# A change to a kernel

A Trainium2 kernel in raw Bass for eight cores. Each change is traced through the code before it is run; then its result is given, and at the end why.

## The inputs

From the reference program:

~~~python
kernel_name = 'mk_hybrid_d2_jaxref_1024_d737d4'
~~~

The reference program's inputs, by name, type and shape, before any split over the cores:

~~~text
L0_attn_a_x: float32 [8, 2048, 1024]
L0_attn_a_W_qkv: float32 [3072, 1024]
L0_attn_a_W_out: float32 [1024, 1024]
L0_attn_a_b_out: float32 [1024]
L0_attn_b_W_q: float32 [1024, 1024]
L0_attn_b_W_k: float32 [1024, 1024]
L0_attn_b_W_v: float32 [1024, 1024]
L0_attn_b_W_o: float32 [1024, 1024]
L0_attn_b_k_lod1: float32 [64, 2048]
L0_attn_b_v_lod1: float32 [64, 2048]
L0_attn_b_k_lod2: float32 [64, 2048]
L0_attn_b_v_lod2: float32 [64, 2048]
L0_ffn_w12: float32 [8, 2048, 1024]
L0_ffn_w3: float32 [8, 1024, 1024]
L0_ffn_shared_w1: float32 [4096, 1024]
L0_ffn_shared_w2: float32 [4096, 1024]
L0_ffn_shared_w3: float32 [1024, 4096]
L0_ffn_router_w: float32 [8, 1024]
L0_ffn_expert_bias: float32 [8]
L1_attn_a_W_DQ: float32 [1024, 32]
L1_attn_a_b_DQ: float32 [32]
L1_attn_a_W_UQ: float32 [32, 1024]
L1_attn_a_b_UQ: float32 [1024]
L1_attn_a_W_DKV: float32 [1024, 32]
L1_attn_a_b_DKV: float32 [32]
L1_attn_a_W_UK: float32 [32, 1024]
L1_attn_a_b_UK: float32 [1024]
L1_attn_a_W_UV: float32 [32, 1024]
L1_attn_a_b_UV: float32 [1024]
L1_attn_a_W_QR: float32 [32, 256]
L1_attn_a_b_QR: float32 [256]
L1_attn_a_W_KR: float32 [1024, 32]
L1_attn_a_b_KR: float32 [32]
L1_attn_a_W_O: float32 [1024, 1024]
L1_attn_a_b_O: float32 [1024]
L1_attn_b_Wq_w: float32 [1024, 1024]
L1_attn_b_Wq_b: float32 [1024]
L1_attn_b_Wk_w: float32 [1024, 1024]
L1_attn_b_Wk_b: float32 [1024]
L1_attn_b_Wv_w: float32 [1024, 1024]
L1_attn_b_Wv_b: float32 [1024]
L1_attn_b_Wo_w: float32 [1024, 1024]
L1_attn_b_Wo_b: float32 [1024]
L1_ffn_ln_gamma: float32 [1024]
L1_ffn_ln_beta: float32 [1024]
L1_ffn_mu: float32 [1024, 16, 16]
L1_ffn_scale: float32 [1]
L1_ffn_w1: float32 [16, 1024, 256]
L1_ffn_b1: float32 [16, 256]
L1_ffn_w2: float32 [16, 256, 1024]
L1_ffn_b2: float32 [16, 1024]
~~~

## The kernel

This version passes the check below. Parts that the changes do not touch are left out, as marked.

~~~python
import numpy as np
import ml_dtypes
from contextlib import ExitStack, contextmanager
import concourse.bass as bass
import concourse.mybir as mybir
from concourse.bass_utils import run_bass_kernel_spmd
F32 = mybir.dt.float32
BF16 = mybir.dt.bfloat16
AF = mybir.ActivationFunctionType
ALU = mybir.AluOpType
AX = mybir.AxisListType
BF = ml_dtypes.bfloat16
D = 1024
N = 2048
NT = N // 128
DC = D // 128
# ... lines 17 to 40 left out
        for half in range(2):
# ... lines 42 to 145 left out
class P:
# ... lines 147 to 160 left out
    def put(self, eng, fn, inc, wait):
        w = []
        for it in wait:
            if it is None:
                continue
            self.sem(it[0])
            if self.passed[eng].get(it[0], 0) >= it[1]:
                continue
            self.passed[eng][it[0]] = it[1]
            w = [x for x in w if x[0] != it[0]] + [it]
        tok = None
        if inc:
            self.sem(inc)
            self.cnt[inc] += 16 if inc.startswith("D") else 1
            tok = (inc, self.cnt[inc])
        self.q[eng].append((fn, inc, w))
        return tok
    def mm(self, fn, wait=(), inc=True):
        return self.put("tensor", fn, "pe" if inc else None, wait)
    def ve(self, fn, wait=()):
        return self.put("vector", fn, "dve", wait)
    def sc(self, fn, wait=()):
        return self.put("scalar", fn, "act", wait)
    def po(self, fn, wait=()):
        return self.put("gpsimd", fn, "gp", wait)
    def _emit(self, eng, fn, inc, wait):
# ... lines 187 to 192 left out
        return self.put(eng, fn, inc, w + list(wait or []))
# ... lines 194 to 203 left out
    def dwait(self, tok, eng=None):
# ... lines 205 to 207 left out
    def mmgroup(self, entries):
        last = None
        nn = len(entries)
        for i, (fn, w) in enumerate(entries):
            last = self.t(lambda e, fn=fn, i=i: fn(e, i == 0, i == nn - 1), wait=w)
# ... lines 213 to 215 left out
        tok = None
# ... lines 217 to 220 left out
    def bar(self, engines=("tensor", "vector", "scalar", "gpsimd")):
        waits = [(s, cc) for s, cc in self.cnt.items() if cc > 0]
        for en in engines:
            self.put(en, None, None, waits)
# ... lines 225 to 228 left out
    def flush(self, blk):
        for en in ENGINES:
# ... lines 231 to 233 left out
            def runner(e, items=items):
                for fn, inc, waits in items:
                    ahead = waits if fn is None else waits[:-1]
# ... lines 237 to 258 left out
def _sbt(nc, name, shape, dt):
    _UNIQ[0] += 1
    return nc.sbuf_tensor(f"{name}_{_UNIQ[0]}", shape, dt)
def _pst(nc, name, shape, dt):
    _UNIQ[0] += 1
    return nc.psum_tensor(f"{name}_{_UNIQ[0]}", shape, dt)
def make_ctx(nc, es, p, W, io_names):
    c = Ctx()
    c.nc, c.es, c.p, c.W = nc, es, p, W
    c.hbm = {}
    for name, arr in W.items():
        dt = BF16 if arr.dtype == BF else F32
        c.hbm[name] = nc.dram_tensor(name, list(arr.shape), dt, kind="ExternalInput").ap()
    for name, shape, kind in io_names:
        c.hbm[name] = nc.dram_tensor(name, shape, F32, kind=kind).ap()
    sb = lambda nm, sh, dt=F32: es.enter_context(_sbt(nc, "S_" + nm, sh, dt))
    c.sb = sb
    c.xT = [sb(f"xT{i}", [128, N]) for i in range(DC)]
    c.yT = [sb(f"yT{i}", [128, N], BF16) for i in range(DC)]
    c.ident = sb("ident", [128, 128], BF16)
# ... lines 279 to 285 stand in the diff
    c.epscol = sb("epscol", [128, 1])
    return c
def load_consts(c):
    p = c.p
    p.v(lambda e: e.memset(c.epscol[:], 1e-5))
    p.v(lambda e: e.memset(c.ones_bf[:], 1.0))
    tok = p.dma(lambda e: e.dma_start(
        out=c.tri[:], in_=c.hbm["mask_step"][:, STEP_OFF:STEP_OFF + 128]))
    for nm, dst in (("ident_bf", c.ident), ("ones_col_bf", c.ones_col_bf),
                    ("ones_row_bf", c.ones_row_bf)):
        tok = p.dma(lambda e, nm=nm, dst=dst: e.dma_start(out=dst[:], in_=c.hbm[nm]))
# ... lines 297 to 301 left out
        self.free = []
def ln_bufs(c, E, double=False):
    L = Ctx()
    L.xb = [E(_sbt(c.nc, f"nxb{i}", [128, 512], BF16)) for i in range(4)]
    L.sq = [E(_sbt(c.nc, f"nsq{i}", [128, 512], BF16)) for i in range(4)]
# ... lines 307 to 323 left out
def ln_stats(c, L, nb, bsum, bsq, xtok):
    p = c.p
    sl = slice(512 * nb, 512 * (nb + 1))
    for i in range(DC):
# ... lines 328 to 331 left out
        sq = p.sc(lambda e, r=r, i=i: e.activation(L.sq[r][:], c.xT[i][:, sl], AF.Square),
# ... lines 333 to 339 left out
        last = (L.xbfree[r], L.sqfree[r])
# ... lines 341 to 346 left out
    bsum.free = [mean]
    bsq.free = [var]
# ... lines 349 to 359 left out
def ln_norm(c, L, nb, stats, ytok, gcol=None, bcol=None, gtok=()):
    p = c.p
    mean, rs = stats
    sl = slice(512 * nb, 512 * (nb + 1))
# ... lines 364 to 382 left out
def load_wide(c, name, dst, col0, cols, sem, wait=()):
    src = c.hbm[name].rearrange("(i p) c -> p i c", p=128)
    tok = None
    for h in range(2):
        tok = c.p.put("gpsimd", lambda e, h=h: e.dma_start(
            out=dst[:, 4 * h:4 * h + 4, :], in_=src[:, 4 * h:4 * h + 4, col0:col0 + cols]),
            sem, wait)
    return tok
def emit_attn(c, cfg):
# ... lines 392 to 394 left out
    with scope(c) as ses:
        E = ses.enter_context
        vt = E(_sbt(nc, "avt", [128, NT, 1024], BF16))
        kt_ = [E(_sbt(nc, f"akt{i}", [128, N], BF16)) for i in range(2)]
        wqk = [[E(_sbt(nc, f"awqk{i}{j}", [128, DC, 128], BF16)) for j in range(2)]
               for i in range(2)]
# ... lines 401 to 403 left out
        nb_mx = E(_sbt(nc, "anbm", [128, 8], F32))
        nb_t = E(_sbt(nc, "anbt", [128, 8], F32))
        nbias = [E(_sbt(nc, f"anb{i}", [128, 1], F32)) for i in range(2)]
        qa = [E(_sbt(nc, f"aqa{i}", [128, N], BF16)) for i in range(4)]
        ps = E(_pst(nc, "aps", [128, 8 * 512], F32))
        bank = [Bank(ps[:, 512 * i:512 * (i + 1)]) for i in range(8)]
# ... lines 410 to 416 left out
        w_t = {}
        def load_qk(pr, wait=()):
            w_t[pr] = [load_wide(c, cfg["w" + k], wqk[pr % 2][j], cfg[k + "off"] + 128 * pr,
                                 128, f"Dw{k}{pr % 2}", wait) for j, k in enumerate("qk")]
# ... lines 421 to 423 left out
        for j, nm in enumerate(("bq_col", "bk_col", "bout_col")):
# ... lines 425 to 429 left out
        ytok = {}
        v_t = {}
        qk_t = {}
        rot = [0]
        proj_banks = [bank[i] for i in (0, 1, 2, 3)]
        def nxt(banks):
            rot[0] += 1
            return banks[rot[0] % len(banks)]
        def v_tile(nt, b, h):
            yt = ytok[nt // 4]
            tok = p.group([lambda e, st, sp, i=i: e.matmul(
                b.ap, c.yT[i][:, 128 * nt:128 * (nt + 1)],
                wvo[:, i, 512 * h:512 * h + 512], start=st, stop=sp) for i in range(DC)],
                b.free + [yt[-1], wv_t[h]])
            dst = vt[:, nt, 512 * h:512 * h + 512]
            if bv[0] is None:
                ev = p.ve(lambda e: e.tensor_copy(dst, b.ap), [tok])
            else:
                ev = p.ve(lambda e: e.tensor_tensor(
                    dst, b.ap, bv[0][:, 512 * h:512 * h + 512], ALU.add), [tok, bv[1]])
            b.free = [ev]
            v_t[nt] = ev
            return tok
        def qk_block(pr, j, nb, b, wait=()):
            sl = slice(512 * nb, 512 * (nb + 1))
            w = wqk[pr % 2][j]
            for i in range(DC):
                tok = p.mm(lambda e, i=i: e.matmul(
                    b.ap, w[:, i, :], c.yT[i][:, sl], start=(i == 0), stop=(i == DC - 1)),
                    b.free + [ytok[nb][-1], w_t[pr][j]] if i == 0 else (), inc=(i == DC - 1))
                if i < DC - 1:
                    yield
            dst = qa[pr] if j == 0 else kt_[pr % 2]
            s = scale if j == 0 else 1.0
            if cfg.get("bq_col"):
                ev = p.ve(lambda e: e.tensor_scalar(
                    dst[:, sl], b.ap, bcols[:, 8 * j + pr:8 * j + pr + 1], s,
                    ALU.add, ALU.mult), [tok] + b_t + list(wait))
            else:
                ev = p.ve(lambda e: e.tensor_scalar_mul(dst[:, sl], b.ap, s),
                          [tok] + list(wait))
            b.free = [ev]
            qk_t[(pr, j, nb)] = ev
            qk_t[(pr, "mm")] = tok
            yield
        nb_free = [None]
        nb_tok = {}
        exp_last = {}
# ... lines 478 to 532 left out
        pt = [E(_sbt(nc, f"apt{i}", [128, 2, 512], BF16)) for i in range(3)]
# ... lines 534 to 540 left out
        fb = [bank[6], bank[7]]
        for _ in norm_bound(0, fb):
            pass
        wo_t = p.put("gpsimd", lambda e: e.dma_start(
            out=wvo[:, 0:4, :], in_=c.hbm[cfg["wo"]].rearrange("(i p) c -> p i c", p=128)[:, 0:4, :]),
            "Dwo", [wv_last])
        wo_t = p.put("gpsimd", lambda e: e.dma_start(
            out=wvo[:, 4:8, :], in_=c.hbm[cfg["wo"]].rearrange("(i p) c -> p i c", p=128)[:, 4:8, :]),
            "Dwo", [wv_last])
        ao_t = {}
        def outproj(qb):
            sl = slice(512 * qb, 512 * (qb + 1))
            for oc in range(DC):
                b = nxt(fb)
                for i in range(DC):
                    tok = p.mm(lambda e, i=i, oc=oc, b=b: e.matmul(
                        b.ap, wvo[:, i, 128 * oc:128 * (oc + 1)], qa[i][:, sl],
                        start=(i == 0), stop=(i == DC - 1)),
                        b.free + [ao_t[(7, qb)], wo_t] if i == 0 else (), inc=(i == DC - 1))
                    if i < DC - 1:
                        yield
                b.free = [p.ve(lambda e, oc=oc, b=b: e.scalar_tensor_tensor(
                    c.xT[oc][:, sl], b.ap, bcols[:, 16 + oc:17 + oc], c.xT[oc][:, sl],
                    ALU.add, ALU.add), [tok] + b_t + xadd)]
                yield
        def next_pair(pr, kfree):
            for j in range(2):
                for nb in range(4):
                    yield from qk_block(pr, j, nb, nxt(fb),
                                        ln_done + ([kfree] if j == 1 else []))
            if pr + 1 < 8:
                load_qk(pr + 1, [qk_t[(pr - 1, "mm")]])
            yield from norm_bound(pr, fb)
        steps = []
        for pr in range(8):
# ... lines 576 to 579 left out
        per_pair = len(steps) // 8
        fill = []
        def run_fill(n):
            while n > 0 and fill:
                try:
                    next(fill[0])
                    n -= 1
                except StopIteration:
                    fill.pop(0)
        exps = {}
        avs = {}
        s_last = {}
# ... lines 592 to 660 left out
    dt = lambda n, s, d: nc.dram_tensor(n, s, d, kind="Internal").ap()
    c.mw = [dt(f"mwbf{u}", [1024, 4096], BF16) for u in range(6)]
    c.ytok = dt("mytok", [N, 1024], BF16)
# ... lines 664 to 667 left out
def moe_cast(c, n, wait=()):
    for _ in range(n):
# ... lines 670 to 674 left out
        c.mw_t = c.p.put("gpsimd", lambda e, u=u, rows=rows: e.dma_start(
            out=c.mw[u][rows, :], in_=c.hbm["moe_u"][u, rows, :]), "Dmc", wait)
def emit_moe(c):
# ... lines 678 to 680 left out
    with scope(c) as ses:
        E = ses.enter_context
# ... lines 683 to 693 left out
        pair = E(_sbt(nc, "mpair", [128, 2, NT, 2], F32))
        ps = E(_pst(nc, "mps", [128, 8 * 512], F32))
        bank = [Bank(ps[:, 512 * i:512 * (i + 1)]) for i in range(8)]
        rot = [0]
        def nxt(banks):
            rot[0] += 1
            return banks[rot[0] % len(banks)]
        s12_t, s3_t = {}, {}
        def load_s12(k, wait=()):
            if k < 32:
                s12_t[k] = p.put("gpsimd", lambda e: e.dma_start(
                    out=sw12[k % 3][:], in_=c.hbm["moe_sw12_p"][k]), f"Dms{k % 3}", wait)
        def load_s3(u, wait=()):
            if u < 8:
                s3_t[u] = p.put("gpsimd", lambda e: e.dma_start(
                    out=sw3[u % 2][:], in_=c.hbm["moe_sw3_p"][u]), f"Dmt{u % 2}", wait)
# ... lines 710 to 715 left out
        for nm, dst in (("m_ltri", tri), ("m_idf", idf), ("m_tokid", tokid)):
            cst = p.put("sync", lambda e, nm=nm, dst=dst: e.dma_start(
                out=dst[:], in_=c.hbm[nm]), "Dmq", ())
        with scope(c) as les:
# ... lines 720 to 775 left out
            V = lambda fn, w=(): p.ve(fn, w)
# ... lines 777 to 796 left out
            mt = V(lambda e: e.tensor_tensor(mk[:], gt[:], eq[:], ALU.add), [a])
# ... lines 798 to 939 left out
        def routed():
# ... lines 941 to 947 left out
            def turn(src, dst, wait, wfree):
# ... lines 949 to 1044 left out
        for _ in range(26):
# ... lines 1046 to 1053 left out
        for x in collect():
            for _ in range(2):
                next(sh, 0)
        for _ in sh:
            pass
        p.barall()
def emit_l0b(c):
    p, nc = c.p, c.nc
    SC = 1.0 / 8.0
    with scope(c) as ses:
        E = ses.enter_context
        qa = [E(_sbt(nc, f"bqa{i}", [128, N], BF16)) for i in range(8)]
        vt = [E(_sbt(nc, f"bvt{i}", [128, NT, 256], BF16)) for i in range(2)]
        kt_ = [E(_sbt(nc, f"bkt{i}", [128, N], BF16)) for i in range(2)]
        wbuf = E(_sbt(nc, "bwb", [128, 8192], BF16))
        lent6, lent7 = c.xT[6][:].bitcast(BF16), c.xT[7][:].bitcast(BF16)
        cos2, sin2 = lent6[:, 0:N], lent6[:, N:2 * N]
# ... lines 1071 to 1076 stand in the diff
        k1sb = E(_sbt(nc, "bk1", [128, 64], BF16))
        nb_mx = E(_sbt(nc, "bnbm", [128, 8], F32))
        nb_t = E(_sbt(nc, "bnbt", [128, 8], F32))
        nbias = [E(_sbt(nc, f"bnb{i}", [128, 2], F32)) for i in range(2)]
        ps = E(_pst(nc, "bps", [128, 8 * 512], F32))
        bank = [Bank(ps[:, 512 * i:512 * (i + 1)]) for i in range(8)]
        fb = [bank[6], bank[7]]
        wqk = [[wbuf[:, 1024 * (2 * i + j):1024 * (2 * i + j + 1)].rearrange(
# ... lines 1085 to 1087 left out
        wo = wbuf[:].rearrange("p (i x) -> p i x", i=DC)
        w_t = {}
        wv_t = {}
        def load_qk(pr, wait=()):
            w_t[pr] = [p.put("gpsimd", lambda e, j=j, k=k: e.dma_start(
                out=wqk[pr % 2][j], in_=c.hbm[f"l0b_w{k}_p"][pr]), f"Dw{k}{pr % 2}", wait)
                for j, k in enumerate("qk")]
        def load_v(g, wait=()):
            wv_t[g] = p.put("gpsimd", lambda e: e.dma_start(
# ... lines 1097 to 1105 stand in the diff
        p.dma(lambda e: e.dma_start(out=edge[:], in_=c.hbm["l0b_edge"]))
        c_t = p.dma(lambda e: e.dma_start(out=eb2[:], in_=c.hbm["l0b_e128"]))
        ytok = {}
        rot = [0]
        def nxt(banks):
            rot[0] += 1
            return banks[rot[0] % len(banks)]
        v_t = {}
        v_mm = {}
        qk_t = {}
        nb_tok = {}
        exp_last = {}
# ... lines 1118 to 1137 stand in the diff
                if nb < 4:
                    st = ln_stats(c, L, nb, bank[4 + 2 * (nb % 2)], bank[5 + 2 * (nb % 2)],
                                  None)
                    ytok[nb] = []
# ... lines 1142 to 1149 stand in the diff
            rope_t = p.put("gpsimd", lambda e: e.dma_start(out=sin2, in_=c.hbm["rope_sin2"]),
# ... lines 1151 to 1231 stand in the diff
                    ro = 64 * h
                    tok = p.mm(lambda e, g=g, ro=ro, b=b: e.matmul(
                        b.ap[ro:ro + 64, 0:64], kl2[ro:ro + 64, 64 * g:64 * (g + 1)],
# ... lines 1235 to 1248 stand in the diff
                        ro = 64 * h
                        tok = p.mm(lambda e, q=q, nt=nt, h=h, ro=ro, bs=bs: e.matmul(
                            bs[h].ap[:, 64 * q:64 * (q + 1)],
                            qa[pr][ro:ro + 64, 128 * nt:128 * (nt + 1)],
# ... lines 1253 to 1260 stand in the diff
                    for q in range(8):
                        mx = p.ve(lambda e, q=q, h=h, v3=v3: e.max(t8[h][:, q, :], v3[:, q, :]),
                                  [tok, t8_free[h]])
                    ge = p.ve(lambda e, h=h, v3=v3: e.tensor_tensor(
# ... lines 1265 to 1278 stand in the diff
                        tok = p.mm(lambda e, q=q, tv=tv: e.transpose(
                            tv[:, 128 * q:128 * (q + 1)],
# ... lines 1281 to 1311 stand in the diff
        m_t = {}
        m_free = {}
        mk = [0]
        def edge_mask(pr, qb, j):
            r = mk[0] % 6
            k = mk[0]
# ... lines 1318 to 1324 stand in the diff
                tok = p.mm(lambda e, h=h, ro=ro: e.matmul(
                    bs[h].ap[:, 0:128], eb2[ro:ro + 64, 128 * kt:128 * (kt + 1)],
                    selT[pr % 2][ro:ro + 64, q0:q0 + 128], start=True, stop=True),
                    w, inc=(h == 1))
                w = ()
            for h in range(2):
                m = p.ve(lambda e, h=h: e.tensor_tensor(
                    mring[r][:, h, :], bs[h].ap[:, 0:128], edge[:], ALU.max),
# ... lines 1333 to 1378 stand in the diff
                tl = [(kt, "sel", 0) for kt in range(max(0, 4 * qb - 4))]
                tl += [(4 * qb - 4 + j, "edge", j) for j in range(4)] if qb else []
                tl += [(4 * qb + j, "diag", j) for j in range(4)]
                for idx, (kt, kind, j) in enumerate(tl):
                    steps.append((pr, qb, kt, kind, j, idx == 0, idx == len(tl) - 1))
        per_pair = len(steps) // 8
        exps = {}
        avs = {}
        fin = [None]
        def score_step(t):
# ... lines 1389 to 1395 stand in the diff
                tok = p.mm(lambda e, h=h, ro=ro: e.matmul(
                    sb2[:, h, q0:512], kt_[pr % 2][ro:ro + 64, 128 * kt:128 * (kt + 1)],
                    qa[pr][ro:ro + 64, 512 * qb + q0:512 * (qb + 1)],
                    start=True, stop=(kind == "diag")), w, inc=(h == 1 and kind == "diag"))
                w = ()
            if kind != "diag":
                w = [sel_t[(pr, qb // 2)], c_t]
                for h in range(2):
                    ro = 64 * h
                    tok = p.mm(lambda e, h=h, ro=ro: e.matmul(
                        sb2[:, h, :], eb2[ro:ro + 64, 128 * kt:128 * (kt + 1)],
                        selF[pr % 2][ro:ro + 64, 512 * qb:512 * (qb + 1)],
                        start=False, stop=True), w, inc=(h == 1))
                    w = ()
            s_last[pr] = tok
            col = 0 if kind == "diag" else 1
# ... lines 1412 to 1427 stand in the diff
                    pb[:, :, 128 * j:128 * j + 128], ALU.mult, ALU.mult), [ex, m])
                m_free[k] = ex
            exps[t] = ex
# ... lines 1431 to 1437 stand in the diff
                col = 128 * (pr % 2) + 64 * h
                p.mm(lambda e, h=h, col=col: e.matmul(
                    ob.ap[64 * h:64 * h + 64, q0:512], vt[g % 2][:, kt, col:col + 64],
                    pb[:, h, q0:512], start=first, stop=last), w, inc=False)
                w = ()
            w = sb_.free if first else ()
            for h in range(2):
                tok = p.mm(lambda e, h=h: e.matmul(
                    sb_.ap[64 * h:64 * h + 64, q0:512], c.ones_bf[:, 0:64],
                    pb[:, h, q0:512], start=first, stop=last), w, inc=(h == 1))
                w = ()
            avs[t] = tok
            av_last[pr] = tok
            if last:
                sl = slice(512 * qb, 512 * (qb + 1))
                c1 = p.ve(lambda e: e.tensor_copy(o_sb[:], ob.ap), [tok, fin[0]])
                l1 = p.sc(lambda e: e.activation(s_sb[:], sb_.ap, AF.Ln), [tok, fin[0]])
                ob.free, sb_.free = [c1], [l1]
                l2 = p.sc(lambda e: e.activation(s_sb[:], s_sb[:], AF.Exp, scale=-1.0), [l1])
# ... lines 1457 to 1487 stand in the diff
    SC = float(1.0 / np.sqrt(160.0))
    with scope(c) as ses:
        E = ses.enter_context
        wc = E(_sbt(nc, "lwc", [128, DC, 96], BF16))
# ... lines 1492 to 1499 left out
        wo = E(_sbt(nc, "lwo", [128, DC, 1024], BF16))
# ... lines 1501 to 1505 left out
        qa = [E(_sbt(nc, f"lqa{i}", [128, 4, 512], BF16)) for i in range(2)]
        pt = [E(_sbt(nc, f"lpt{i}", [128, 2, 512], BF16)) for i in range(4)]
# ... lines 1508 to 1517 left out
        bank = [Bank(ps[:, 512 * i:512 * (i + 1)]) for i in range(8)]
        def cast_in(dst, name, sem):
            return p.put("gpsimd", lambda e: e.dma_start(out=dst, in_=c.hbm[name]), sem, ())
# ... lines 1521 to 1524 left out
        wo_t = cast_in(wo[:], "l1a_wo_p", "Dl2")
# ... lines 1526 to 1533 left out
        def nxt(banks):
            rot[0] += 1
            return banks[rot[0] % len(banks)]
        fb = [bank[6], bank[7]]
        sq_free = [None]
        def norm_max(src, rows, out, banks, wait):
            sq = p.ve(lambda e: e.tensor_mul(sqk[0:rows, :], src, src), wait + [sq_free[0]])
# ... lines 1541 to 1550 left out
        v_t = []
        with scope(c) as les:
            L = ln_bufs(c, les.enter_context)
            ytok = {}
            def latents(nb):
# ... lines 1556 to 1568 left out
                for j in range(4):
                    kt = 4 * nb + j
# ... lines 1571 to 1578 left out
            for nb in range(5):
                if nb < 4:
                    st = ln_stats(c, L, nb, bank[4 + 2 * (nb % 2)], bank[5 + 2 * (nb % 2)],
# ... lines 1582 to 1668 left out
        def outproj(qb):
            sl = slice(512 * qb, 512 * (qb + 1))
            for oc in range(DC):
                b = nxt(fb)
                w = b.free + [ol_t[(qb, 0)], ol_t[(qb, 1)], ow_t[0]]
                for g in range(2):
                    mm = p.mm(lambda e, g=g, oc=oc, b=b: e.matmul(
                        b.ap, wuvo[g][:, 128 * oc:128 * (oc + 1)], ol[qb % 2][g][:],
                        start=(g == 0), stop=(g == 1)), w, inc=(g == 1))
                    w = ()
                b.free = [p.ve(lambda e, oc=oc, b=b: e.scalar_tensor_tensor(
                    c.xT[oc][:, sl], b.ap, bout[:, oc:oc + 1], c.xT[oc][:, sl],
                    ALU.add, ALU.add), [mm])]
                ol_free[qb] = mm
                yield
# ... lines 1684 to 1687 left out
        for _ in prep(0):
            pass
        fill = []
        def run_fill(n):
            while n > 0 and fill:
                try:
                    next(fill[0])
                    n -= 1
                except StopIteration:
                    fill.pop(0)
        steps = [(u, kt) for u in range(8) for kt in range(NT)]
        exps = {}
        avs = {}
        fin = [None]
        def score_step(t, h2):
            u, kt = steps[t]
            sb2 = sps[h2]
            pb = pt[(2 * t + h2) % 4]
            w = s_free[h2] + [qa_t[u], k_t[kt // 4]]
            for j in range(2):
                mm = p.mm(lambda e, j=j: e.matmul(
                    sb2[:, j, :], ka[:, 128 * kt:128 * (kt + 1)],
                    qa[u % 2][:, 2 * h2 + j, :], start=True, stop=True), w, inc=(j == 1))
                w = ()
            s_done[u] = mm
            exps[(t, h2)] = p.sc(lambda e: e.activation(
                pb[:], sb2, AF.Exp, bias=nbias[u % 2][:, 0:1]),
                [mm, nb_t[u], avs.get(t - 2)])
            s_free[h2] = [exps[(t, h2)]]
            e_done[u] = exps[(t, h2)]
# ... lines 1718 to 1760 left out
        E = ses.enter_context
# ... lines 1762 to 1779 left out
        bank = [Bank(ps[:, 512 * i:512 * (i + 1)]) for i in range(8)]
        mu_t = p.put("gpsimd", lambda e: e.dma_start(out=mub[:], in_=c.hbm["sm_mu_p"]),
                     "Ds0", ())
        w_t = {}
# ... lines 1784 to 1791 left out
        for ex in range(RING):
            load_expert(ex)
        for nm, dst in (("sm_gamma_col", gcol[:]), ("sm_beta_col", bcol[:]),
                        ("sm_b1_p", b1[:])):
# ... lines 1796 to 1800 left out
        def nxt(banks):
            rot[0] += 1
            return banks[rot[0] % len(banks)]
# ... lines 1804 to 1929 left out
        b2 = E(_sbt(nc, "sb2", [128, 1024], F32))
# ... lines 1931 to 2032 left out
        for nb in range(4):
# ... lines 2034 to 2066 left out
def build_program(W, steps):
    nc = bass.Bass("TRN2", target_bir_lowering=False)
    with ExitStack() as es:
# ... lines 2070 to 2074 left out
        tok = None
# ... lines 2076 to 2083 left out
        tok = None
        for i in range(DC):
            tok = p.dma(lambda e, i=i: e.dma_start(
                out=c.hbm["xout"][128 * i:128 * (i + 1), :], in_=c.xT[i][:]),
                wait=[("dve", p.cnt.get("dve", 0)), ("act", p.cnt.get("act", 0))])
# ... lines 2089 to 2092 left out
    _ = (inputs["L0_attn_b_v_lod1"], inputs["L0_attn_b_k_lod2"],
         inputs["L0_attn_b_v_lod2"])
# ... lines 2095 to 2106 left out
~~~

## The check

Each version is built for the chip and then run in the instruction-level simulator with its race detector on. The run must end, and the outputs must be finite and agree with the reference within bounds. A version can fail by a data race, a semaphore race, a deadlock, NaN or inf, wrong values, a read of memory that it has not written, or a refusal by the build. The simulator fills memory that was never written with NaN and refuses most reads of bytes that still belong to an earlier tile. The race detector takes semaphore waits and drains, with what follows from them, as order. Queue order serves between TensorE's matmuls and transposes, except in the row-tile case below; on another engine it does not order a compute instruction's write after an earlier compute instruction's read, whatever the distance. It also counts as data races, when nothing orders them, two engines on one PSUM bank and 32-partition quadrant, reads included; two matmuls from different row tiles of one tiling mode into one bank and quadrant; and two Pool instructions in which different Q7 cores both read or both write the same 16 partitions, the cores being counted from each operand's start partition. A wait on an engine's compute instruction covers its earlier compute instructions. Most reads of SBUF or PSUM bytes last written under another tensor's name are refused, padding included.

## Change 1, to the kernel above

~~~diff
--- before.py
+++ after.py
@@ -279,7 +279,7 @@
     c.ones_col_bf = sb("ones_col_bf", [128, 1], BF16)
     c.ones_row_bf = sb("ones_row_bf", [1, 128], BF16)
     c.ones_bf = sb("ones_bf", [128, 128], BF16)
-    c.spill = nc.dram_tensor("spill", [256, N], F32, kind="Internal").ap()
+    c.spill = nc.dram_tensor("spill", [384, N], F32, kind="Internal").ap()
     moe_hbm(c)
     c.tri = sb("tri", [128, 128], BF16)
     c.negb = sb("negb", [128, 2])
@@ -1071,6 +1071,10 @@
         kl2 = lent7[:, 0:N]
         selb = lent7[:, N:N + 1024].rearrange("p (q h t) -> p q h t", q=8, h=2)
         fmask = lent7[:, N + 1024:N + 2048].rearrange("p (n t) -> p n t", n=NT)
+        lent5 = c.xT[5][:].bitcast(BF16)
+        t1, t8 = c.xT[5][:, 0:512], [c.xT[5][:, 1024 + 64 * i:1088 + 64 * i].rearrange(
+            "p (a b) -> p a b", a=8) for i in range(2)]
+        hs, sqb = lent5[:, 1024:1536], lent5[:, 1536:2048]
         eb2 = E(_sbt(nc, "beb", [128, N], BF16))
         pisb = E(_sbt(nc, "bpi", [128, 128], BF16))
         edge = E(_sbt(nc, "bedge", [128, 128], BF16))
@@ -1097,9 +1101,9 @@
                 out=wv[g % 2], in_=c.hbm["l0b_wv_p"][g]), f"Dwv{g % 2}", wait)
         load_v(0)
         load_qk(0)
-        for i in (6, 7):
+        for i in (5, 6, 7):
             spill_t = p.put("sync", lambda e, i=i: e.dma_start(
-                out=c.spill[128 * (i - 6):128 * (i - 5), :], in_=c.xT[i][:]), "Dsp", ())
+                out=c.spill[128 * (i - 5):128 * (i - 4), :], in_=c.xT[i][:]), "Dsp", ())
         load_qk(1)
         load_v(1)
         p.dma(lambda e: e.dma_start(out=pisb[:], in_=c.hbm["pi128T"]))
@@ -1118,20 +1122,49 @@
         sel_t = {}
         av_last = {}
         s_last = {}
-        def v_tile(g, nt, b):
-            for i in range(DC):
+        def take():
+            ok = [b for b in fb if not b.open]
+            if not ok:
+                return None
+            b = min(ok, key=lambda b: b.at)
+            b.open = True
+            return b
+        def give(b, free):
+            b.free = free
+            b.open = False
+            b.at = clock[0]
+        clock = [0.0]
+        for b in fb:
+            b.open, b.at = False, 0.0
+        def v_evict(g, nt, b, tok):
+            ev = p.sc(lambda e: e.activation(vt[g % 2][:, nt, :], b.ap[:, 0:256], AF.Copy),
+                      [tok, av_last.get(2 * g - 3)])
+            v_t[g] = ev
+            v_mm[g] = tok
+            return [ev]
+        def v_mms(g, nt, b, parts):
+            for i in parts:
                 tok = p.mm(lambda e, i=i: e.matmul(
                     b.ap[:, 0:256], c.yT[i][:, 128 * nt:128 * (nt + 1)], wv[g % 2][:, i, :],
                     start=(i == 0), stop=(i == DC - 1)),
                     b.free + [ytok[nt // 4][-1], wv_t[g]] if i == 0 else (), inc=(i == DC - 1))
-                if i % 2 and i < DC - 1:
-                    yield 1
-            ev = p.sc(lambda e: e.activation(vt[g % 2][:, nt, :], b.ap[:, 0:256], AF.Copy),
-                      [tok, av_last.get(2 * g - 3)])
-            b.free = [ev]
-            v_t[g] = ev
-            v_mm[g] = tok
-            yield
+            return tok
+        def v_stream(g):
+            for nt in range(NT):
+                while True:
+                    b = take()
+                    if b:
+                        break
+                    yield None
+                v_mms(g, nt, b, range(4))
+                yield 2, 0
+                tok = v_mms(g, nt, b, range(4, DC))
+                give(b, v_evict(g, nt, b, tok))
+                yield 2, 0
+            if g + 1 < 4:
+                load_v(g + 1, [v_mm[g - 1]])
+            v_done[g] = True
+        v_done = {0: True}
         with scope(c) as les:
             L = ln_bufs(c, les.enter_context)
             for nb in range(5):
@@ -1142,8 +1175,8 @@
                     ln_norm(c, L, nb, st, ytok[nb])
                 if nb > 0:
                     for nt in range(4 * nb - 4, 4 * nb):
-                        for _ in v_tile(0, nt, nxt(bank[0:4])):
-                            pass
+                        b = nxt(bank[0:4])
+                        b.free = v_evict(0, nt, b, v_mms(0, nt, b, range(DC)))
             ln_done = list(L.done)
             p.put("gpsimd", lambda e: e.dma_start(out=cos2, in_=c.hbm["rope_cos2"]), "Dl0",
                   ln_done + [spill_t])
@@ -1151,81 +1184,113 @@
                            "Dl0", ())
             kl_t = p.put("gpsimd", lambda e: e.dma_start(out=kl2, in_=c.hbm["l0b_klod1gT2"]),
                          "Dl1", ())
-        pt = [E(_sbt(nc, f"bpt{i}", [128, 2, 512], BF16)) for i in range(3)]
+        pt = [E(_sbt(nc, f"bpt{i}", [128, 2, 512], BF16)) for i in range(4)]
         o_sb = E(_sbt(nc, "bosb", [128, 512], F32))
         s_sb = E(_sbt(nc, "bssb", [128, 512], F32))
         selF = [E(_sbt(nc, f"bsf{i}", [128, N], BF16)) for i in range(2)]
         selT = [E(_sbt(nc, f"bst{i}", [128, N], BF16)) for i in range(2)]
         mring = [E(_sbt(nc, f"bmr{i}", [128, 2, 128], BF16)) for i in range(6)]
-        t1 = E(_sbt(nc, "bt1", [128, 512], F32))
-        hs = E(_sbt(nc, "bhs", [128, 512], BF16))
-        t8 = [E(_sbt(nc, f"bt8{i}", [128, 8, 8], F32)) for i in range(2)]
         t8_free = [None, None]
         fm_t = p.put("sync", lambda e: e.dma_start(out=fmask, in_=c.hbm["l0b_touch"]),
                      "Dfm", ln_done + [spill_t])
         hs_free = [None]
         t1_free = [None]
-        def qk_block(pr, j, nb):
-            sl = slice(512 * nb, 512 * (nb + 1))
-            w = wqk[pr % 2][j]
-            b = nxt(fb)
-            for i in range(DC):
-                tok = p.mm(lambda e, i=i, b=b: e.matmul(
-                    b.ap, w[:, i, :], c.yT[i][:, sl], start=(i == 0), stop=(i == DC - 1)),
-                    b.free + [ytok[nb][-1], w_t[pr][j]] if i == 0 else (), inc=(i == DC - 1))
-                if i < DC - 1:
-                    yield 1
-            qk_t[(pr, "mm")] = tok
-            dst = qa[pr] if j == 0 else kt_[pr % 2]
-            s = SC if j == 0 else 1.0
-            e1 = p.ve(lambda e, b=b: e.scalar_tensor_tensor(
-                hs[:], b.ap, s, sin2[:, sl], ALU.mult, ALU.mult),
-                [tok, rope_t, hs_free[0]] + ln_done)
-            e2 = p.ve(lambda e, b=b: e.scalar_tensor_tensor(
-                t1[:], b.ap, s, cos2[:, sl], ALU.mult, ALU.mult), [t1_free[0]])
-            b.free = [e2]
-            yield
-            b = nxt(fb)
-            pm = p.mm(lambda e, b=b: e.matmul(b.ap, pisb[:], hs[:], start=True, stop=True),
-                      b.free + [e1, c_t])
-            hs_free[0] = pm
-            e3 = p.ve(lambda e, b=b: e.tensor_tensor(dst[:, sl], t1[:], b.ap, ALU.add),
-                      [pm, e2] + ([s_last.get(pr - 2)] if j == 1 else []))
-            b.free = [e3]
-            t1_free[0] = e3
-            qk_t[(pr, j, nb)] = e3
-            yield
-        def norm_bound(pr):
-            for j in range(2):
-                for nb in range(4):
+        sq_free = [None]
+        def project(pr):
+            order = [(j, nb) for j in (1, 0) for nb in range(4)]
+            e12 = {}
+            for n in range(len(order) + 2):
+                if n < 8:
+                    j, nb = order[n]
                     sl = slice(512 * nb, 512 * (nb + 1))
-                    src = qa[pr] if j == 0 else kt_[pr % 2]
-                    sq = p.sc(lambda e, src=src, sl=sl: e.activation(
-                        hs[:], src[:, sl], AF.Square), [qk_t[(pr, j, nb)], hs_free[0]])
-                    b = nxt(fb)
-                    hs_free[0] = p.mm(lambda e, b=b: e.matmul(
-                        b.ap, c.ones_bf[:], hs[:], start=True, stop=True), b.free + [sq])
-                    m = p.ve(lambda e, b=b, col=4 * j + nb: e.tensor_reduce(
-                        nb_mx[:, col:col + 1], b.ap, AX.X, ALU.max), [hs_free[0]])
-                    b.free = [m]
-                    yield
+                    w = wqk[pr % 2][j]
+                    while True:
+                        b = take()
+                        if b:
+                            break
+                        yield None
+                    for i in range(DC):
+                        tok = p.mm(lambda e, i=i, b=b, w=w, sl=sl: e.matmul(
+                            b.ap, w[:, i, :], c.yT[i][:, sl], start=(i == 0),
+                            stop=(i == DC - 1)),
+                            b.free + [ytok[nb][-1], w_t[pr][j]] if i == 0 else (),
+                            inc=(i == DC - 1))
+                        if i % 2 and i < DC - 1:
+                            yield 2, 0
+                    qk_t[(pr, "mm")] = tok
+                if 1 <= n <= 8:
+                    jj, mb = order[n - 1]
+                    while True:
+                        b2 = take()
+                        if b2:
+                            break
+                        yield None
+                    pm = p.mm(lambda e, b2=b2: e.matmul(b2.ap, pisb[:], hs, start=True,
+                                                        stop=True),
+                              b2.free + [e12[n - 1][0], c_t])
+                    hs_free[0] = pm
+                if n < 8:
+                    s = SC if j == 0 else 1.0
+                    e1 = p.ve(lambda e, b=b, s=s, sl=sl: e.scalar_tensor_tensor(
+                        hs, b.ap, s, sin2[:, sl], ALU.mult, ALU.mult),
+                        [tok, rope_t, hs_free[0]] + ln_done)
+                if 1 <= n <= 8:
+                    dst = (qa[pr] if jj == 0 else kt_[pr % 2])[:, 512 * mb:512 * (mb + 1)]
+                    e3 = p.ve(lambda e, b2=b2, dst=dst: e.tensor_tensor(
+                        dst, t1, b2.ap, ALU.add),
+                        [pm, e12[n - 1][1]] + ([s_last.get(pr - 2)] if jj == 1 else []))
+                    give(b2, [e3])
+                    t1_free[0] = e3
+                    qk_t[(pr, jj, mb)] = e3
+                if n < 8:
+                    e2 = p.ve(lambda e, b=b, s=s, sl=sl: e.scalar_tensor_tensor(
+                        t1, b.ap, s, cos2[:, sl], ALU.mult, ALU.mult), [t1_free[0]])
+                    give(b, [e2])
+                    e12[n] = (e1, e2)
+                yield 3, (0 if n < 8 else 8)
+                if n >= 2:
+                    jj, mb = order[n - 2]
+                    src = (qa[pr] if jj == 0 else kt_[pr % 2])[:, 512 * mb:512 * (mb + 1)]
+                    sq = p.sc(lambda e, src=src: e.activation(sqb, src, AF.Square),
+                              [qk_t[(pr, jj, mb)], sq_free[0]])
+                    yield 0, 6
+                    while True:
+                        b = take()
+                        if b:
+                            break
+                        yield None
+                    sq_free[0] = p.mm(lambda e, b=b: e.matmul(
+                        b.ap, c.ones_bf[:], sqb, start=True, stop=True), b.free + [sq])
+                    m = p.ve(lambda e, b=b, col=4 * jj + mb: e.tensor_reduce(
+                        nb_mx[:, col:col + 1], b.ap, AX.X, ALU.max), [sq_free[0]])
+                    give(b, [m])
+                    yield 1, 0
+            if pr + 1 < 8 and pr > 0:
+                load_qk(pr + 1, [qk_t[(pr - 1, "mm")]])
             m1 = p.ve(lambda e: e.tensor_reduce(nb_t[:, 0:1], nb_mx[:, 0:4], AX.X, ALU.max), [m])
             m2 = p.ve(lambda e: e.tensor_reduce(nb_t[:, 1:2], nb_mx[:, 4:8], AX.X, ALU.max), [m])
             m3 = p.ve(lambda e: e.tensor_mul(nb_t[:, 2:3], nb_t[:, 0:1], nb_t[:, 1:2]), [m2])
             l1 = p.sc(lambda e: e.activation(nb_t[:, 3:4], nb_t[:, 2:3], AF.Ln), [m3])
             l2 = p.sc(lambda e: e.activation(nb_t[:, 4:5], nb_t[:, 3:4], AF.Exp, scale=0.5),
                       [l1])
+            yield 0, 6
             p.ve(lambda e: e.tensor_scalar(
                 nbias[pr % 2][:, 0:1], nb_t[:, 4:5], -1.0, -2.0, ALU.mult, ALU.add),
                 [l2, exp_last.get(pr - 2)])
             nb_tok[pr] = p.ve(lambda e: e.tensor_scalar(
                 nbias[pr % 2][:, 1:2], nb_t[:, 4:5], -1.0, -130.0, ALU.mult, ALU.add))
-            yield
         k1_free = [None]
         sb_free = [None]
         def select(pr):
             kk = kt_[pr % 2]
-            b = nxt(fb)
+            while (pr, 1, 3) not in qk_t:
+                yield None
+            yield 0, 6
+            while True:
+                b = take()
+                if b:
+                    break
+                yield None
             w = b.free + [qk_t[(pr, 1, 3)], kl_t]
             for g in range(32):
                 for h in range(2):
@@ -1235,14 +1300,20 @@
                         kk[ro:ro + 64, :].rearrange("p (t g) -> p g t", g=32)[:, g, :],
                         start=(g == 0), stop=(g == 31)), w, inc=(g == 31 and h == 1))
                     w = ()
-                if g % 4 == 3 and g < 31:
-                    yield 1
+                if g % 8 == 7 and g < 31:
+                    yield 2, 0
             k1 = p.ve(lambda e, b=b: e.tensor_copy(k1sb[:], b.ap[:, 0:64]), [tok, k1_free[0]])
-            b.free = [k1]
-            yield
+            give(b, [k1])
+            while (pr, 0, 3) not in qk_t:
+                yield None
+            yield 2, 6
             for half in range(2):
-                bs = [nxt(fb), nxt(fb)]
-                w = bs[0].free + bs[1].free + [k1]
+                while True:
+                    if not (fb[0].open or fb[1].open):
+                        bs = [take(), take()]
+                        break
+                    yield None
+                w = bs[0].free + bs[1].free + [k1, qk_t[(pr, 0, 2 * half + 1)]]
                 for q in range(8):
                     nt = 8 * half + q
                     for h in range(2):
@@ -1253,8 +1324,6 @@
                             k1sb[ro:ro + 64, :], start=True, stop=True),
                             w, inc=(q == 7 and h == 1))
                         w = ()
-                    if q == 3:
-                        yield 1
                 k1_free[0] = tok
                 for h in range(2):
                     v3 = bs[h].ap.rearrange("p (q t) -> p q t", q=8)
@@ -1265,14 +1334,19 @@
                         selb[:, :, h, :], v3, t8[h][:, :, 7:8].broadcast_to([128, 8, 64]),
                         ALU.is_ge), [mx, sb_free[0]])
                     t8_free[h] = ge
-                    bs[h].free = [ge]
-                yield
+                    give(bs[h], [ge])
+                yield 2, 24
                 for kind, dst in ((0, selT[pr % 2]), (1, selF[pr % 2])):
                     if kind == 1:
                         ge = p.ve(lambda e, half=half: e.tensor_tensor(
                             selb, selb, fmask[:, 8 * half:8 * half + 8, :].unsqueeze(
                                 2).broadcast_to([128, 8, 2, 64]), ALU.max), [sb_free[0], fm_t])
-                    b = nxt(fb)
+                        yield 0, 10
+                    while True:
+                        b = take()
+                        if b:
+                            break
+                        yield None
                     tv = b.ap.bitcast(BF16)
                     w = b.free + [ge]
                     for q in range(8):
@@ -1281,31 +1355,13 @@
                             selb[:, q, :, :].rearrange("p h t -> p (h t)"), c.ident[:]),
                             w, inc=(q == 7))
                         w = ()
-                        if q == 3:
-                            yield 1
                     sb_free[0] = tok
                     ev = p.sc(lambda e, tv=tv, half=half, dst=dst: e.activation(
                         dst[:, 1024 * half:1024 * (half + 1)], tv, AF.Copy),
                         [tok, s_last.get(pr - 2)])
-                    b.free = [ev]
+                    give(b, [ev])
                     sel_t[(pr, half)] = ev
-                    yield
-        def next_pair(pr):
-            for j in range(2):
-                for nb in range(4):
-                    yield from qk_block(pr, j, nb)
-            if pr + 1 < 8 and pr > 0:
-                load_qk(pr + 1, [qk_t[(pr - 1, "mm")]])
-            yield from norm_bound(pr)
-            yield from select(pr)
-            if pr % 2 == 0 and pr > 0:
-                g = pr // 2
-                for nt in range(NT):
-                    yield from v_tile(g, nt, nxt(fb))
-                if g + 1 < 4:
-                    load_v(g + 1, [v_mm[g - 1]])
-            ready[pr] = True
-        ready = {}
+                    yield 2, (0 if kind else 4)
         wo_t = [None]
         back_t = [None]
         ao_t = {}
@@ -1318,7 +1374,7 @@
             mk[0] += 1
             kt = 4 * qb - 4 + j
             q0 = 512 * qb + 128 * j
-            bs = [nxt(fb), nxt(fb)]
+            bs = fb
             w = bs[0].free + bs[1].free + [sel_t[(pr, 0)], sel_t[(pr, 1)], c_t]
             for h in range(2):
                 ro = 64 * h
@@ -1333,46 +1389,63 @@
                     [tok, m_free.get(k - 6)])
                 bs[h].free = [m]
             m_t[(pr, qb, j)] = (m, r, k)
-            s_last[(pr, "edge")] = tok
-            yield
         def outproj(qb):
             sl = slice(512 * qb, 512 * (qb + 1))
+            yield 0, 8
             for oc in range(DC):
-                b = nxt(fb)
+                while True:
+                    b = take()
+                    if b:
+                        break
+                    yield None
                 for i in range(DC):
                     tok = p.mm(lambda e, i=i, oc=oc, b=b: e.matmul(
                         b.ap, wo[:, i, 128 * oc:128 * (oc + 1)], qa[i][:, sl],
                         start=(i == 0), stop=(i == DC - 1)),
                         b.free + [ao_t[(7, qb)], wo_t[0]] if i == 0 else (),
                         inc=(i == DC - 1))
-                    if i < DC - 1:
-                        yield 1
-                b.free = [p.ve(lambda e, oc=oc, b=b: e.tensor_tensor(
+                    if i % 2 and i < DC - 1:
+                        yield 2, 0
+                give(b, [p.ve(lambda e, oc=oc, b=b: e.tensor_tensor(
                     c.xT[oc][:, sl], c.xT[oc][:, sl], b.ap, ALU.add),
-                    [tok] + ([back_t[0]] if oc > 5 else []))]
-                yield
+                    [tok] + ([back_t[0]] if oc > 4 else []))])
+                yield 2, 0
         sps = [ps[:, 1024 * i:1024 * (i + 1)].rearrange("p (h x) -> p h x", h=2)
                for i in range(2)]
         s_free = [bank[0].free + bank[1].free, bank[2].free + bank[3].free]
         ob, sb_ = bank[4], bank[5]
-        for _ in next_pair(0):
-            pass
-        fill = []
-        urgent = []
-        held = [None]
+        streams = []
+        def add_stream(gen, first=False):
+            streams.insert(0 if first else len(streams), [gen, 0.0])
+        def one(force=False):
+            for st in list(streams):
+                if st[1] > clock[0] and not force:
+                    continue
+                try:
+                    r = next(st[0])
+                except StopIteration:
+                    streams.remove(st)
+                    return 0
+                if r is None:
+                    continue
+                clock[0] += r[0]
+                st[1] = clock[0] + r[1]
+                return r[0]
+            return None
         def run_fill(n):
-            while n > 0 and (fill or urgent):
-                if urgent and not held[0]:
-                    for _ in urgent.pop(0):
-                        n -= 1
+            while n > 0 or fb[0].open or fb[1].open:
+                r = one()
+                if r is None:
+                    if not (fb[0].open or fb[1].open):
+                        return
+                    one(True)
                     continue
-                if not fill:
-                    return
-                try:
-                    held[0] = next(fill[0])
-                    n -= 1
-                except StopIteration:
-                    fill.pop(0)
+                n -= r
+        add_stream(select(0))
+        add_stream(project(0))
+        while streams:
+            if one() is None:
+                one(True)
         steps = []
         for pr in range(8):
             for qb in range(4):
@@ -1389,7 +1462,7 @@
             pr, qb, kt, kind, j, first, last = steps[t]
             q0 = 128 * j if kind == "diag" else 0
             sb2 = sps[t % 2]
-            pb = pt[t % 3]
+            pb = pt[t % 4]
             w = s_free[t % 2] + [qk_t[(pr, 0, qb)], qk_t[(pr, 1, kt // 4)]]
             for h in range(2):
                 ro = 64 * h
@@ -1412,16 +1485,19 @@
             ex = p.sc(lambda e: e.activation(
                 pb[:, :, q0:512], sb2[:, :, q0:512], AF.Exp,
                 bias=nbias[pr % 2][:, col:col + 1]),
-                [tok, nb_tok[pr], avs.get(t - 3)] + ln_done)
+                [tok, nb_tok[pr], avs.get(t - 4)] + ln_done)
             s_free[t % 2] = [ex]
-            exp_last[pr] = ex
+            exp_last[pr] = exps[t] = ex
+        def weigh(t):
+            pr, qb, kt, kind, j, first, last = steps[t]
+            q0 = 128 * j if kind == "diag" else 0
+            pb = pt[t % 4]
+            ex = exps[t]
             if kind == "diag":
                 ex = p.ve(lambda e: e.tensor_mul(
                     pb[:, :, q0:q0 + 128], pb[:, :, q0:q0 + 128],
                     c.tri[:].unsqueeze(1).broadcast_to([128, 2, 128])), [ex])
             elif kind == "edge":
-                while (pr, qb, j) not in m_t:
-                    run_fill(1)
                 m, r, k = m_t[(pr, qb, j)]
                 ex = p.ve(lambda e: e.scalar_tensor_tensor(
                     pb[:, :, 128 * j:128 * j + 128], mring[r][:], 1.0 / 128.0,
@@ -1431,7 +1507,7 @@
         def av_step(t):
             pr, qb, kt, kind, j, first, last = steps[t]
             q0 = 128 * j if kind == "diag" else 0
-            pb = pt[t % 3]
+            pb = pt[t % 4]
             g = pr // 2
             w = [exps[t], v_t[g]] + (ob.free if first else [])
             for h in range(2):
@@ -1457,31 +1533,45 @@
                 fin[0] = ao_t[(pr, qb)] = p.ve(lambda e: e.tensor_mul(
                     qa[pr][:, sl], o_sb[:], s_sb[:]), [c1, l2])
                 if pr == 7:
-                    fill.append(outproj(qb))
-        for t in range(len(steps)):
-            pr, qb, kt, kind, j, first, last = steps[t]
-            if t % per_pair == 0:
-                while pr not in ready:
-                    run_fill(1)
-                if pr < 7:
-                    fill.append(next_pair(pr + 1))
-                else:
-                    wo_t[0] = p.put("gpsimd", lambda e: e.dma_start(
-                        out=wo, in_=c.hbm["l0b_wo_p"]), "Dwo",
-                        [qk_t[(7, "mm")], v_mm[3]])
-                    for i in (6, 7):
-                        back_t[0] = p.put("sync", lambda e, i=i: e.dma_start(
-                            out=c.xT[i][:], in_=c.spill[128 * (i - 6):128 * (i - 5), :]),
-                            "Dbk", [qk_t[(7, 1, 3)], sel_t[(7, 1)]])
-            ahead = steps[min(t + 4, len(steps) - 1)]
-            if ahead[3] == "edge":
-                urgent.append(edge_mask(ahead[0], ahead[1], ahead[4]))
-            score_step(t)
-            run_fill(4)
+                    add_stream(outproj(qb))
+        for t in range(0, len(steps) + 2, 2):
+            if t < len(steps):
+                pr = steps[t][0]
+                if t % per_pair == 0:
+                    while ((pr, 1) not in sel_t or pr not in nb_tok or pr // 2 not in v_done):
+                        if one() is None:
+                            one(True)
+                    if pr < 7:
+                        add_stream(project(pr + 1), True)
+                        add_stream(select(pr + 1), True)
+                    else:
+                        wo_t[0] = p.put("gpsimd", lambda e: e.dma_start(
+                            out=wo, in_=c.hbm["l0b_wo_p"]), "Dwo",
+                            [qk_t[(7, "mm")], v_mm[3]])
+                        for i in (5, 6, 7):
+                            back_t[0] = p.put("sync", lambda e, i=i: e.dma_start(
+                                out=c.xT[i][:], in_=c.spill[128 * (i - 5):128 * (i - 4), :]),
+                                "Dbk", [qk_t[(7, 1, 3)], qk_t[(7, 0, 3)], sel_t[(7, 1)],
+                                         sq_free[0]])
+                if t % per_pair == 2 and pr % 2 == 0 and pr < 6:
+                    add_stream(v_stream(pr // 2 + 1))
+                score_step(t)
+                score_step(t + 1)
             if t > 0:
+                weigh(t - 2)
+                weigh(t - 1)
+            for a in (t + 4, t + 5):
+                if a < len(steps) and steps[a][3] == "edge":
+                    edge_mask(steps[a][0], steps[a][1], steps[a][4])
+            clock[0] += 4
+            run_fill(8)
+            if t > 0:
+                av_step(t - 2)
                 av_step(t - 1)
-        av_step(len(steps) - 1)
-        run_fill(10 ** 6)
+                clock[0] += 4
+        while streams:
+            if one() is None:
+                one(True)
         p.barall()
 def emit_l1a(c):
     p, nc = c.p, c.nc
~~~

### Trace

1. The hunks, in order.
 - `c.spill` grows from 256 to 384 rows.
 - `xT[5]` is lent: `t1` takes bytes 0-2047, `hs` 2048-3071, `sqb` 3072-4095, and the two `t8` 4096-4607.
 - The spill loop covers i = 5, 6, 7 on semaphore Dsp.
 - `take`/`give` mark banks 6 and 7 open or closed. V work becomes `v_stream`.
 - `pt` goes to 4 slots; the own tensors for `t1`, `hs`, `t8` go.
 - `project` replaces `qk_block` and `norm_bound`. `select` gets waits and delays.
 - `next_pair` and its `ready[pr]` flag go. `edge_mask` uses `fb` directly.
 - `outproj` takes and gives banks, and waits for `back_t` when oc > 4.
 - Streams with a `clock` replace fill/urgent. Exp, `weigh` and `av_step` work two steps at a time. The pair start waits on `sel_t`, `nb_tok`, `v_done`, and the restore loop covers 5, 6, 7.

2. Spill indices: i=5 gives rows 0:128 and i=7 gives 256:384, so 384 rows suffice. The restore uses the same formula. The SBUF change is +2048 (`pt`) - 2048 - 1024 - 512, a net decrease.

3. Can the first write into `xT[5]` overtake the spill? `e1` waits `rope_t` and `ln_done`. `rope_t` is a gpsimd DMA queued behind the `cos2` DMA, whose wait includes `spill_t` (Dsp, last of three, so the full count). `sqb` is written by ScalarE after `qk_t`, which is later than `e1`; the `t8` writes follow on VectorE. Ordered.

4. `hs` and `t1` rotation. n=0: `e1` writes `hs`, `e2` writes `t1`. n=1: `pm` waits `e12[0][0]`, then `e1` waits `hs_free` = that `pm`; `e3` waits `pm` and the old `e2`; the new `e2` waits `t1_free` = `e3`. n=8 has only `pm` and `e3`; n=9 only the norm. `sqb` is guarded by `sq_free`. These waits are semaphore waits even on one engine. Closed.

5. `pt` with 4 slots: iteration t emits scores t and t+1, which need `avs` t-4 and t-3. Both were emitted at the end of iteration t-2. At t = 320 the loop still weighs and accumulates 318 and 319. `mring`: a mask for step a ≤ t+5 needs `m_free[k-6]`, belonging to a step ≤ t-1, already weighed. Closed.

6. Can banks deadlock? `select` takes its pair only when both are closed and holds nothing meanwhile. `project` may hold one while wanting another, but `v_stream`, or the k1 part of `select`, gives its bank back without needing a second. Closed.

7. Can `edge_mask` hit an open bank? `run_fill` leaves only with both closed. The exposed place is the pair start, where `one()` runs outside `run_fill` and index 4 of the pair is already an edge step. This calls for running the scheduler by hand. A pair has 4+8+12+16 = 40 steps, so 20 iterations; each adds 8 to `clock` plus the work done.
 - With a V stream (pairs 0, 2, 4), V fills the 6-unit norm delays. `project` does about one n per iteration, qk (0,3) appears in iteration 8, half 0's scores in iteration 9. V ends near iteration 11, `sel_t[(pr,1)]` is set near iteration 16. The next start is clean.
 - Without V (pairs 1, 3, 5, 6), the norm's `yield 0, 6` makes `one()` return None with nothing open, and `run_fill` returns. Thus n=2 falls in iteration 2, n=3 in 4, n=4 in 6, n=7 in 12, n=8 in 14. `select` does half 0's scores in iteration 15 (delay 24), selT of half 0 in about 18, the `ge` in 19. Half 1 is not begun.
 So the pair start after these finds `(pr, 1)` missing and loops on `one()`. By then only `select` and at most the tail of `project` remain, without a bank open at exit. The `edge_mask` question closes.

8. At which point does that loop exit? Its test is `(pr, 1) not in sel_t or pr not in nb_tok or ...`. In `select`, the loop `for kind, dst in ((0, selT...), (1, selF...))` executes `sel_t[(pr, half)] = ev` for each kind. For half 1 the key first appears at kind 0, the selT copy, followed by `yield 2, (0 if kind else 4)`. The test is made after every `one()`, so the loop exits there with kind 1 of half 1 not emitted. The removed `ready[pr] = True` stood after the whole of `select`.

9. Does this harm an inner pair, say pr=2? The remainder of `select(2)` must write selF columns 1024-2047 before qb=2 reads them at index 12, iteration 6. It sits behind `select(3)` and `project(3)`. In iterations 0-2 `project` uses the budget; in iteration 3 the norm delay lets the remainder emit `ge`; by iteration 4 or 5 it emits transposes and copy and updates `sel_t`. The qb=2 scores then wait the newer token. `edge_mask` reads only selT. Inner pairs survive.

10. Pair 7. Pair 6 has no V (`pr < 6`), so the iterations are those without V; the leftover of `select(6)` adds only 2 clock units. At the start of pair 7 `(7,1)` is absent, the loop runs, and exits after selT of half 1. Immediately the else branch emits the restore DMAs of `c.xT[5..7]`, waiting `qk_t[(7, 1, 3)]`, `qk_t[(7, 0, 3)]`, `sel_t[(7, 1)]`, `sq_free[0]`. Here `sel_t[(7, 1)]` is the selT copy's token.
 Afterwards a stream turn emits the remaining part:
 `ge = p.ve(... selb, selb, fmask[:, 8 * half:...] ..., ALU.max), [sb_free[0], fm_t])`, then eight transposes reading `selb`.
 `selb` is `lent7[:, N:N + 1024]` and `fmask` is `lent7[:, N + 1024:N + 2048]`, both inside `xT[7]`, exactly what the i=7 restore writes. The `ge` waits only the transposes of kind 0 and the old fmask load, not Dbk. The DMA does not wait this `ge` or these transposes, which come later in the queues.

11. Could some other wait order them? VectorE gets `back_t` only in `outproj` for oc > 4, added after the first `last` step and later than the `ge` turn or at any rate not before it: `outproj(0)` is added in the t=4 iteration with delay 8 and stands behind the leftover stream. With no other work in pair 7, `run_fill` of the first iterations runs the leftover `ge` and transposes at once. The DMA's completion is on a semaphore; the Trainium skill's DMA page says that completion semaphore is the ordering an author has. Nothing waits it here. Two writers (DMA and VectorE) of the same `selb` bytes, plus a read of `fmask` against the DMA write, are unordered.

12. Remaining: `wo_t` waits the last projection and `v_mm[3]`, and the projection and V weights in `wbuf` have no later reader. `nb_mx` and `nb_t` reuse is ordered through `qk_t`, `sq` and `sq_free`. Closed.

13. Weighing: the restore of `xT[7]` against the late selF work of pair 7 is present in the emitted program on every schedule. It would also risk wrong values in `xT[7]` and the mask, but the race detector meets the unordered accesses first. Forecast: a data race.

Verdict before the run: it fails with a data race (chance of passing: 7 in 100).

### Result

The version failed with a data race.

~~~text
RaceCondition: Single-core race (core 0)
READ(S_xT7_8) without proper synchronization with prior op WRITE(S_xT7_8) that updates Dbk to 48, but this READ only waited on Dbk >= 0. The prior op is SDMA packets on HWDGE queue of SP (qSPDynamicHW) engines 0,1,2,3,4,5,6,7,8,9,10,11,12,13,14,15 (#86 on engine 0).
Prior Instruction I-21964 :  SP DMACopy out=[dt.float32@S_xT7_8_set:[[2048, 128], [1, 2048]]] in=[dt.float32@spill_set+524288:[[2048, 128], [1, 2048]]] queue=qSPDynamicHW mode=Copy oob_is_err=True cce_op=AluOpType.bypass single_packet=False ant_dge_precooked=True  update:S[Dbk]+=16
Current Instruction I-21212 : DVE TensorTensor out=[dt.bfloat16@S_xT7_8_set+2048:[[4096, 128], [1, 1024]]] in=[dt.bfloat16@S_xT7_8_set+2048:[[4096, 128], [1, 1024]], dt.bfloat16@S_xT7_8_set+3584:[[4096, 128], [64, 8], [0, 2], [1, 64]]] op=AluOpType.max  update:S[dve]++1
~~~

## Trying a fix

Step 10 found this: the DVE TensorTensor I-21212 is the late selF `ge` touching `selb` and `fmask` in S_xT7_8, and I-21964 is the restore raising Dbk to 48. The premature `sel_t[(pr, half)] = ev` lets the pair start pass; only kind 1 should publish that key.

~~~diff
--- before.py
+++ after.py
@@ -1361,5 +1361,6 @@
                         [tok, s_last.get(pr - 2)])
                     give(b, [ev])
-                    sel_t[(pr, half)] = ev
+                    if kind == 1:
+                        sel_t[(pr, half)] = ev
                     yield 2, (0 if kind else 4)
         wo_t = [None]
~~~

The pair start now runs on until the selF copy of half 1 is emitted. Its ScalarE token follows the transposes, which follow `ge`, so the restores wait for every lent reader, and the token covers the earlier selT copy. The key still exists before any mask or score asks for it, and the bank is given back first. The risk is a bank left open at a later loop exit, or a hidden fault in the restored tail. Chance of passing: 87 in 100.

The patched version passed the check.

The pass confirms that publishing the key with the selF copy makes the restores wait behind the last uses of `selb` and `fmask`; the patched version was not run on a chip. It cures the fault. It gives up emitting an inner pair's first scores before its last selF copy. A done flag set at the end of `select` and tested at the pair start would also serve. The pass proves no other hunk alone.

## Why change 1 failed

The deciding rule is that a DMA is held back by the counts that it, or what is queued ahead of it on its engine, waits for, and a token covers only what was emitted up to it. The detector's message applies it, and the Trainium skill's DMA page makes the completion semaphore the order. Before the change, `ready[pr]` opened pair 7 only once `sel_t[(7, 1)]` held the selF token. A chip can be harmed (not run): restored floats may be read as mask, or `ge` may overwrite restored `xT[7]`.

The trace in hindsight. Step 8 decided it, finding that the pair-start test is met at kind 0; step 10 carried it to the restore, and the printed pair is the one it named. Step 4 slips where it says that n=8 has only `pm` and `e3`: `if n >= 2` holds there too, so the norm of `order[6]` is emitted as well, guarded by `sq_free`, and the waits on `hs` and `t1` are as the step gives them. The iteration numbers in steps 7 and 9 are hand estimates of the scheduler. The failing run confirms the early exit for pair 7 only. It does not settle step 9's claim that inner pairs survive the early exit, and the patched version removes that exit for them too. Its pass agrees with the bank claims of steps 6 and 7 for the order it emits, not for the failing version's.

To carry over. When a completion flag set after a whole routine is replaced by a dictionary key that a loop writes more than once, check at which write the waiting test first succeeds, and whether buffers handed back on that token still have later users.
